# A change to a kernel

A Trainium2 kernel in raw Bass. Each change is traced through the code before it is run; then its result is given, and at the end why.

## The inputs

From the reference program:

~~~python
kernel_name = 'mk_adj_resnorm_d1_adj_r2_3b2b76'
_drawn_inputs = setup_inputs
def setup_inputs(seed: int=0):
    np.random.seed(seed)
    _w = jnp.asarray
    def _rec_inputs():
        import jax
        import jax.numpy as jnp
        _gk = jax.random.key(seed)
        x = -0.0002422 + 1 * jax.random.normal(jax.random.fold_in(_gk, 1), (128, 64, 512), jnp.float32)
        _a = jax.random.bernoulli(jax.random.fold_in(_gk, 2), 0.125, (128, 64, 64))
        _a = jnp.logical_or(_a, jnp.swapaxes(_a, -1, -2))
        _a = jnp.logical_or(_a, jnp.eye(64, dtype=bool))
        adj = _a.astype(jnp.int32)
        return (x, adj)
    x, adj = _rec_inputs()
    def _L0_gnn_setup():
        import jax, jax.numpy as jnp
        import numpy as np
        IN_DIM = 512
        OUT_DIM = 512
        BATCH = 128
        NUM_OBJS = 100
        key = jax.random.key(seed)
        k1, k2, k3, k4, k5 = jax.random.split(key, 5)
        stdv = 1.0 / np.sqrt(OUT_DIM)
        feature = jax.random.normal(k1, (BATCH, NUM_OBJS, IN_DIM), dtype=jnp.float32)
        graph = jax.random.randint(k2, (BATCH, NUM_OBJS, NUM_OBJS), 0, 2, dtype=jnp.int32)
        weight = jax.random.uniform(k3, (IN_DIM, OUT_DIM), dtype=jnp.float32, minval=-stdv, maxval=stdv)
        wq = jax.random.uniform(k4, (IN_DIM, OUT_DIM), dtype=jnp.float32, minval=-stdv, maxval=stdv)
        wk = jax.random.uniform(k5, (IN_DIM, OUT_DIM), dtype=jnp.float32, minval=-stdv, maxval=stdv)
        return {'feature': feature, 'graph': graph, 'weight': weight, 'wq': wq, 'wk': wk}
    _L0_gnn_all = _L0_gnn_setup()
    _L0_gnn_in = {k: v for k, v in _L0_gnn_all.items() if k in ('weight', 'wq', 'wk')}
    del _L0_gnn_all
    return {'x': x, 'adj': adj, 'L0_gnn_weight': _L0_gnn_in['weight'], 'L0_gnn_wq': _L0_gnn_in['wq'], 'L0_gnn_wk': _L0_gnn_in['wk']}
def setup_inputs(seed=0):
    import zlib
    import numpy as np
    out = dict(_drawn_inputs(seed))
    spreads = {}
    factors = {}
    for name, (base, spread) in spreads.items():
        noise = np.random.default_rng([zlib.crc32(name.encode()), seed]).standard_normal(out[name].shape)
        drawn = base * np.exp(spread * noise) if base else spread * noise
        out[name] = jnp.asarray(drawn.astype(out[name].dtype))
    for name, factor in factors.items():
        out[name] = (out[name] * factor).astype(out[name].dtype)
    return out
~~~

## The kernel

This version passes the check below.

~~~python
from contextlib import ExitStack
import concourse.bass as bass
from concourse import mybir
ALU = mybir.AluOpType
ACT = mybir.ActivationFunctionType
AX_X = mybir.AxisListType.X
F32 = mybir.dt.float32
F32R = mybir.dt.float32r
I32 = mybir.dt.int32
P = 128
Q = 32
EPS = 1e-5
HIGH, LOW = 0, 1
def gnn_layer(nc: bass.Bass, x, adj, weight, wq, wk, out):
    B, N, D = x.shape
    C = D // P
    R = 4
    TB = P // N
    GB = R * TB
    ROWS = R * P
    G = B // GB
    H = C // 2
    assert D == 512 and N == 64 and B % (2 * GB) == 0 and ROWS == D and P // Q == C
    x_rows = x.rearrange("(g r b) n d -> g (b n) r d", r=R, b=TB)
    out_rows = out.rearrange("(g r b) n d -> g (b n) r d", r=R, b=TB)
    x_cols = x.rearrange("(g b) (k a) (q f) -> g q a (b k) f", b=GB, a=Q, f=P)
    wk_cols = wk.rearrange("(t j a) (q f) -> j q a t f", j=C, a=Q, f=P)
    w_rows = weight.rearrange("(q b e) d -> q e b d", q=C, e=Q)
    wq_rows = wq.rearrange("(j p) d -> p j d", p=P)
    adj_blocks = adj.rearrange("(r t) (k a) (h c) -> t h k a r c", t=TB, a=Q, c=Q)
    with ExitStack() as ctx:
        def sb(name, shape, dt=F32):
            return ctx.enter_context(nc.sbuf_tensor(name, shape, dt))
        def sem(name):
            return ctx.enter_context(nc.semaphore(name))
        w_split = sb("w_split", [P, C, 2, D], F32R)
        m_split = sb("m_split", [P, C, 2, D], F32R)
        xT = sb("xT", [P, 2, C, 2, ROWS], F32R)
        zT = sb("zT", [P, C, 2, ROWS], F32R)
        v = sb("v", [P, R, 2, D], F32R)
        blocks = sb("blocks", [P, 2, R, P], F32R)
        x_sb = sb("x_sb", [P, 2, R, D])
        x_quads = sb("x_quads", [P, ROWS // Q, P])
        halfT = sb("halfT", [P, 2, H, ROWS])
        y = sb("y", [P, 2, R, D])
        w_raw = x_sb[:, 1]
        wk_quads = y[:, 0].rearrange("p r (s f) -> p (r s) f", f=P)
        wq_raw = y[:, 1]
        wkT, wqT = xT[:, 1], zT[:]
        tileT = halfT[:].rearrange("p h b n -> p (h b n)").rearrange("p (r b n) -> p r b n", r=R, n=P)
        identity = sb("identity", [P, P])
        adj_sb = sb("adj_sb", [P, G * R, N], I32)
        linked = sb("linked", [P, R, N])
        mask = sb("mask", [P, R, N])
        logits = sb("logits", [P, R, N])
        neg_max = sb("neg_max", [P, R])
        total = sb("total", [P, R])
        inverse = sb("inverse", [P, R])
        probs = sb("probs", [P, R, N])
        stats = sb("stats", [P, R, 6])
        stats_end = sb("stats_end", [P, 2, 6])
        moments = sb("moments", [P, R, 2])
        var_eps = sb("var_eps", [P, R])
        rstd = sb("rstd", [P, R])
        mean_rstd = sb("mean_rstd", [P, R])
        shift = sb("shift", [P, R])
        eps = sb("eps", [P, R])
        minus_half = sb("minus_half", [P, R])
        minus_one = sb("minus_one", [P, R])
        product = [ctx.enter_context(nc.psum_tensor(f"product{i}", [P, D], F32)) for i in range(4)]
        raw_logits = ctx.enter_context(nc.psum_tensor("raw_logits", [P, R, 2, P], F32))
        attended = [ctx.enter_context(nc.psum_tensor(f"attended{i}", [P, D], F32)) for i in range(2)]
        x_quads_loaded, adj_loaded = sem("x_quads_loaded"), sem("adj_loaded")
        x_tile1_loaded, x_tiles23_loaded, x_tile0_loaded = sem("x_tile1_loaded"), sem("x_tiles23_loaded"), sem("x_tile0_loaded")
        w_loaded = [sem(f"w_loaded{h}") for h in range(2)]
        wq_loaded = [sem(f"wq_loaded{h}") for h in range(2)]
        wk_loaded = [sem(f"wk_loaded{j}") for j in range(4)]
        identity_ready = sem("identity_ready")
        tile_turned, tile_high, tile_low = sem("tile_turned"), sem("tile_high"), sem("tile_low")
        wq_turned, wq_high, wq_low = sem("wq_turned"), sem("wq_high"), sem("wq_low")
        wk_turned, wk_high, wk_low = sem("wk_turned"), sem("wk_high"), sem("wk_low")
        x_loaded = [sem("x_loaded0"), sem("x_loaded1")]
        stored = [sem("stored0"), sem("stored1")]
        blocks_cleared = sem("blocks_cleared")
        constants_ready = sem("constants_ready")
        turned = sem("turned")
        turned_high, turned_low = sem("turned_high"), sem("turned_low")
        w_high, w_low = sem("w_high"), sem("w_low")
        w_low_pool = sem("w_low_pool")
        m_ready, m_high, m_low = sem("m_ready"), sem("m_high"), sem("m_low")
        z_ready, z_high, z_low = sem("z_ready"), sem("z_high"), sem("z_low")
        v_ready, v_high, v_low = sem("v_ready"), sem("v_high"), sem("v_low")
        logits_ready = sem("logits_ready")
        folded = sem("folded")
        compared, mask_ready, masked = sem("compared"), sem("mask_ready"), sem("masked")
        max_ready, shifted = sem("max_ready"), sem("shifted")
        exp_ready, total_ready, inverse_ready = sem("exp_ready"), sem("total_ready"), sem("inverse_ready")
        probs_ready = sem("probs_ready")
        blocks_high, blocks_low = sem("blocks_high"), sem("blocks_low")
        out_ready = sem("out_ready")
        residual_added = sem("residual_added")
        stats_ready, moments_ready = sem("stats_ready"), sem("moments_ready")
        var_ready, rstd_ready, mean_ready = sem("var_ready"), sem("rstd_ready"), sem("mean_ready")
        shift_ready = sem("shift_ready")
        normalised, normalised_end = sem("normalised"), sem("normalised_end")
        def halves_before(g):
            return 2 * g - 2
        FIRST_TILES = (1, 2, 3, 0)
        WK_SLOTS = (1, 2, 3, 1)
        FIRST_UNITS = ((1, 0), (1, 1), (2, 0), (2, 1), (3, 0), (3, 1), (1, 2), (2, 2), (3, 2), (1, 3), (2, 3), (3, 3))
        TURN_WQ_AFTER = (3, 2)
        END_BANKS = (attended[0], attended[1], product[0], product[1], attended[0])
        END = R - 1
        END_V_BANKS = (product[R - 1], product[R - 2])
        HALF_ROWS = (slice(0, D // 2), slice(D // 2, D))
        m_banks = [raw_logits[:, 0:2].rearrange("p r s n -> p (r s n)"),
                   raw_logits[:, 2:4].rearrange("p r s n -> p (r s n)"), attended[0][:], attended[1][:]]
        def load_tiles(queue, quadrants, first, last, loaded):
            blocks_of = slice(first * C, (last + 1) * C)
            for q in quadrants:
                queue.dma_start(x_quads[q * Q:(q + 1) * Q, blocks_of], x_cols[0, q, :, blocks_of]).then_inc(loaded, 16)
        def load_w(queue, quadrants, h):
            for q in quadrants:
                queue.dma_start(w_raw[q * Q:(q + 1) * Q, h * H:(h + 1) * H],
                                w_rows[q, :, h * H:(h + 1) * H]).then_inc(w_loaded[h], 16)
        def load_front(queue, quadrants):
            load_tiles(queue, quadrants, 1, 1, x_tile1_loaded)
            load_w(queue, quadrants, 0)
        def turned_wq(j):
            return m_banks[j].rearrange("p (b k a) -> p b k a", b=C, a=Q)
        def wq_columns(j, s):
            return wqT[:, :, s].rearrange("p b (k q a) -> p b k q a", k=C, q=C)[:, :, :, j]
        def steps(engine, step):
            step(0, 0, 0, first=True)
            with engine.Fori(0, (G - 2) // 2) as i:
                step(2 * i + 1, i, 1)
                step(2 * i + 2, i + 1, 0)
            step(G - 1, (G - 1) // 2, 1, last=True)
        block = ctx.enter_context(nc.Block())
        @block.sync
        def _(sp):
            def load_quads(dst, src, loaded):
                for q in range(C):
                    sp.dma_start(dst[q * Q:(q + 1) * Q], src[q]).then_inc(loaded, 16)
            for slot in range(2):
                sp.sem_inc(stored[slot], 16)
            load_front(sp, (0, 1))
            load_tiles(sp, range(C), 2, 3, x_tiles23_loaded)
            load_w(sp, range(C), 1)
            load_quads(wk_quads[:, 0:C], wk_cols[0], wk_loaded[0])
            for h in range(2):
                sp.dma_start(wq_raw[:, h * H:(h + 1) * H], wq_rows[:, h * H:(h + 1) * H]).then_inc(wq_loaded[h], 16)
            for j in range(1, C):
                load_quads(wk_quads[:, C * j:C * j + C], wk_cols[j], wk_loaded[j])
            load_tiles(sp, range(C), 0, 0, x_tile0_loaded)
            for t in range(TB):
                for h in range(N // Q):
                    for k in range(N // Q):
                        sp.dma_start(adj_sb[(t * 2 + h) * Q:(t * 2 + h + 1) * Q, :, k * Q:(k + 1) * Q],
                                     adj_blocks[t, h, k]).then_inc(adj_loaded, 16)
            def store(g, slot):
                sp.wait_ge(normalised, R * (g + 1))
                sp.dma_start(out_rows[g], y[:, slot]).then_inc(stored[slot], 16)
            def step(g, half, slot, first=False, last=False):
                if not last:
                    if first:
                        sp.wait_ge(tile_turned, R)
                    else:
                        sp.wait_ge(turned, halves_before(g) + 2)
                    load_quads(x_quads[:], x_cols[g + 1], x_quads_loaded)
                if slot == 1 and not first:
                    sp.wait_ge(w_low, H)
                    sp.wait_ge(w_low_pool, C - H)
                sp.dma_start(x_sb[:, slot], x_rows[g]).then_inc(x_loaded[slot], 16)
                if not first:
                    store(g - 1, 1 - slot)
            steps(sp, step)
            for r in range(R):
                if r < END:
                    sp.wait_ge(normalised, R * (G - 1) + r + 1)
                else:
                    sp.wait_ge(normalised_end, 1)
                sp.dma_start(out_rows[G - 1, :, r], y[:, 1, r]).then_inc(stored[1], 16)
            sp.wait_ge(stored[0], 16 * (1 + G // 2))
            sp.wait_ge(stored[1], 16 * (G // 2 + R))
        @block.tensor
        def _(pe):
            def split_product(bank, stationary, moving, chunks=range(C)):
                for c in chunks:
                    for s, t in ((HIGH, HIGH), (HIGH, LOW), (LOW, HIGH)):
                        mm = nc.tensor.matmul(bank, stationary(c, s), moving(c, t),
                                              start=(c == 0 and s == t), stop=(c == C - 1 and s == LOW))
                return mm
            def z_chunk(slot, i):
                split_product(product[i][:], lambda c, s: m_split[:, c, s, i * P:(i + 1) * P],
                              lambda c, s: xT[:, slot, c, s, :]).then_inc(z_ready, 1)
            def v_tile(slot, r):
                split_product(product[r][:], lambda c, s: xT[:, slot, c, s, r * P:(r + 1) * P],
                              lambda c, s: w_split[:, c, s, :]).then_inc(v_ready, 1)
            def logits_of(g, slot):
                pe.wait_ge(z_low, C * g + C)
                for r in range(R):
                    rows = slice(r * P, (r + 1) * P)
                    for c in range(C):
                        nc.tensor.matmul(raw_logits[:, r], zT[:, c, HIGH, rows], xT[:, slot, c, :, rows],
                                         start=(c == 0), stop=False)
                        mm = nc.tensor.matmul(raw_logits[:, r, HIGH], zT[:, c, LOW, rows],
                                              xT[:, slot, c, HIGH, rows], start=False, stop=(c == C - 1))
                mm.then_inc(logits_ready, 1)
            def v_end_half(h):
                split_product(END_V_BANKS[h][:, HALF_ROWS[h]], lambda c, s: xT[:, 1, c, s, END * P:(END + 1) * P],
                              lambda c, s: w_split[:, c, s, HALF_ROWS[h]]).then_inc(v_ready, 1)
            def attend_end(r, n, cols=slice(0, D)):
                pe.wait_ge(v_low, R * (G - 1) + n)
                if n == R + 1:
                    pe.wait_ge(residual_added, R * (G - 1) + 1)
                if r == 0:
                    pe.wait_ge(blocks_high, 2 * G)
                    pe.wait_ge(blocks_low, 2 * G)
                for s, t in ((HIGH, HIGH), (HIGH, LOW), (LOW, HIGH)):
                    mm = nc.tensor.matmul(END_BANKS[n - 1][:, cols], blocks[:, s, r, :], v[:, r, t, cols],
                                          start=(s == t), stop=(s == LOW))
                mm.then_inc(out_ready, 1)
            def attend(g, r):
                if r == 0:
                    pe.wait_ge(v_low, R * g + R)
                if r == 0:
                    pe.wait_ge(blocks_high, 2 * g + 2)
                    pe.wait_ge(blocks_low, 2 * g + 2)
                if r >= 2:
                    pe.wait_ge(residual_added, R * g + r - 1)
                for s, t in ((HIGH, HIGH), (HIGH, LOW), (LOW, HIGH)):
                    mm = nc.tensor.matmul(attended[r % 2][:], blocks[:, s, r, :], v[:, r, t, :],
                                          start=(s == t), stop=(s == LOW))
                mm.then_inc(out_ready, 1)
            def turn_wq(j):
                pe.wait_ge(wq_loaded[j // H], 16)
                for b in range(C):
                    mm = nc.tensor.transpose(m_banks[j][:, b * P:(b + 1) * P],
                                             wq_raw[:, j].rearrange("p (o b) -> p b o", b=C)[:, b], identity[:])
                mm.then_inc(wq_turned, 1)
            def idle_products(n):
                for _ in range(n):
                    nc.tensor.matmul(product[0][:], blocks[:, HIGH, 0, :],
                                     blocks[:, HIGH].rearrange("p r n -> p (r n)"), start=True, stop=True)
            pe.wait_ge(blocks_cleared, 1)
            idle_products(16)
            for r, c in FIRST_UNITS:
                if c == 0:
                    pe.wait_ge(tile_low, r)
                if c < H:
                    pe.wait_ge(w_low, c + 1)
                else:
                    pe.wait_ge(w_low_pool, c - H + 1)
                mm = split_product(product[r][:], lambda c, s: xT[:, 0, c, s, r * P:(r + 1) * P],
                                   lambda c, s: w_split[:, c, s, :], chunks=[c])
                if c == C - 1:
                    mm.then_inc(v_ready, 1)
                if (r, c) == TURN_WQ_AFTER:
                    pe.wait_ge(identity_ready, 2)
                    for j in range(C):
                        turn_wq(j)
            pe.wait_ge(wq_low, C)
            for j in range(C):
                pe.wait_ge(wk_low, j + 1)
                split_product(m_banks[j], lambda c, s: wkT[:, c, s, j * P:(j + 1) * P],
                              lambda c, s: wqT[:, c, s, :]).then_inc(m_ready, 1)
            pe.wait_ge(tile_low, R)
            def step(g, half, slot, first=False, last=False):
                if not first:
                    pe.wait_ge(turned_low, halves_before(g) + 2)
                for i in range(C):
                    if not first:
                        pe.wait_ge(v_low, R * g - R + i + 1)
                    elif i > 0:
                        pe.wait_ge(v_low, i)
                    if first and i == 0:
                        for c in range(C):
                            pe.wait_ge(m_low, c + 1)
                            mm = split_product(product[0][:], lambda c, s: m_split[:, c, s, 0:P],
                                               lambda c, s: xT[:, 0, c, s, :], chunks=[c])
                        mm.then_inc(z_ready, 1)
                    else:
                        z_chunk(slot, i)
                    if not first and i in (1, 2):
                        attend(g - 1, 2 * i - 2)
                        attend(g - 1, 2 * i - 1)
                if last:
                    end_of(g, slot)
                    return
                for r in range(1 if first else R):
                    pe.wait_ge(z_low, C * g + r + 1)
                    v_tile(slot, r)
                    if r == 0:
                        logits_of(g, slot)
                if first:
                    pe.wait_ge(v_low, R)
            def end_of(g, slot):
                pe.wait_ge(z_low, C * g + 1)
                for h in range(2):
                    mm = split_product(product[0][:], lambda c, s: xT[:, slot, c, s, 0:P],
                                       lambda c, s: w_split[:, c, s, :], chunks=range(h * H, (h + 1) * H))
                    if h == 0:
                        logits_of(g, slot)
                mm.then_inc(v_ready, 1)
                for r in range(1, END):
                    v_tile(slot, r)
                attend_end(0, 1)
                attend_end(1, 2)
                v_end_half(0)
                attend_end(2, 3)
                v_end_half(1)
                for h in range(2):
                    attend_end(END, R + h, HALF_ROWS[h])
            steps(pe, step)
        @block.scalar
        def _(act):
            def turn_high(u, s, h, dst):
                act.wait_ge(turned, u + 1)
                nc.scalar.copy(dst[:, h * H:(h + 1) * H, HIGH, :], halfT[:, s]).then_inc(turned_high, 1)
            def tile_part(r, n):
                act.wait_ge(tile_turned, n + 1)
                nc.scalar.copy(xT[:, 0, :, HIGH, r * P:(r + 1) * P], tileT[:, r]).then_inc(tile_high, 1)
            def wq_part(j):
                act.wait_ge(wq_turned, j + 1)
                nc.scalar.copy(wq_columns(j, HIGH), turned_wq(j)).then_inc(wq_high, 1)
            def wk_part(j):
                act.wait_ge(wk_turned, j + 1)
                nc.scalar.copy(wkT[:, :, HIGH, j * P:(j + 1) * P], tileT[:, WK_SLOTS[j]]).then_inc(wk_high, 1)
            def w_part(c):
                act.wait_ge(w_loaded[c // H], 16 * C)
                nc.scalar.copy(w_split[:, c, HIGH, :], w_raw[:, c, :]).then_inc(w_high, 1)
            def m_part(j):
                act.wait_ge(m_ready, j + 1)
                nc.scalar.copy(m_split[:, j, HIGH, :], m_banks[j]).then_inc(m_high, 1)
            def z_part(g, i):
                act.wait_ge(z_ready, C * g + i + 1)
                nc.scalar.copy(zT[:, i, HIGH, :], product[i][:]).then_inc(z_high, 1)
            def v_part(g, r, n=None):
                act.wait_ge(v_ready, R * g + (r if n is None else n) + 1)
                nc.scalar.copy(v[:, r, HIGH, :], product[r][:]).then_inc(v_high, 1)
            def v_end_part(h):
                act.wait_ge(v_ready, R * G + h)
                nc.scalar.copy(v[:, END, HIGH, HALF_ROWS[h]], END_V_BANKS[h][:, HALF_ROWS[h]]).then_inc(v_high, 1)
            def normalise_tile(slot, r):
                nc.scalar.activation(y[:, slot, r, :], y[:, slot, r, :], ACT.Identity, bias=shift[:, r:r + 1],
                                     scale=rstd[:, r:r + 1]).then_inc(normalised, 1)
            def normalise(g, slot):
                act.wait_ge(shift_ready, g + 1)
                for r in range(R):
                    normalise_tile(slot, r)
            load_front(act, (2, 3))
            tile_part(1, 0)
            w_part(0)
            w_part(1)
            tile_part(2, 1)
            tile_part(3, 2)
            w_part(2)
            w_part(3)
            wq_part(0)
            wk_part(0)
            for j in range(1, C):
                wq_part(j)
            v_part(0, FIRST_TILES[0], 0)
            wk_part(1)
            v_part(0, FIRST_TILES[1], 1)
            v_part(0, FIRST_TILES[2], 2)
            wk_part(2)
            wk_part(3)
            tile_part(0, 3)
            for j in range(C):
                m_part(j)
            def step(g, half, slot, first=False, last=False):
                if not first:
                    act.wait_ge(logits_ready, g)
                    act.wait_ge(v_ready, R * g)
                for i in range(C):
                    z_part(g, i)
                    if not last and i in (1, 2):
                        turn_high(halves_before(g + 1) + i - 1, i - 1, i - 1, xT[:, 1 - slot])
                if not first:
                    normalise(g - 1, 1 - slot)
                    act.wait_ge(out_ready, R * g)
                    v_part(g, 0)
                    if not last:
                        v_part(g, 1)
                else:
                    v_part(g, FIRST_TILES[3], 3)
                act.wait_ge(shifted, g + 1)
                nc.scalar.activation(logits[:], logits[:], ACT.Exp).then_inc(exp_ready, 1)
                if not first and not last:
                    v_part(g, 2)
                elif first:
                    act.wait_ge(blocks_cleared, 1)
                act.wait_ge(probs_ready, g + 1)
                for t in range(TB):
                    nc.scalar.copy(blocks[t * N:(t + 1) * N, HIGH, :, t * N:(t + 1) * N],
                                   probs[t * N:(t + 1) * N]).then_inc(blocks_high, 1)
                if last:
                    v_part(g, 1)
                    v_part(g, 2)
                    v_end_part(0)
                    v_end_part(1)
                elif not first:
                    v_part(g, 3)
            steps(act, step)
            for r in range(END):
                act.wait_ge(shift_ready, G + r)
                normalise_tile(1, r)
        @block.vector
        def _(dve):
            def turn(u, h, src, first=False):
                if not first:
                    dve.wait_ge(turned_low, u - 1)
                nc.vector.transpose(halfT[:, h].rearrange("p b (k a) -> p b k a", a=Q),
                                    src.rearrange("p k (b c) -> p b k c", c=Q)[:, h * H:(h + 1) * H]).then_inc(turned, 1)
            def turn_tile(r, loaded):
                dve.wait_ge(loaded, 16 * C)
                nc.vector.transpose(tileT[:, r].rearrange("p b (k a) -> p b k a", a=Q),
                                    x_quads[:, C * r:C * r + C].rearrange("p k (b c) -> p b k c", c=Q)
                                    ).then_inc(tile_turned, 1)
            def tile_part(r, n):
                dve.wait_ge(tile_high, n + 1)
                rows = slice(r * P, (r + 1) * P)
                nc.vector.tensor_tensor(xT[:, 0, :, LOW, rows], tileT[:, r], xT[:, 0, :, HIGH, rows].bitcast(F32),
                                        ALU.subtract).then_inc(tile_low, 1)
            def wq_part(j):
                dve.wait_ge(wq_high, j + 1)
                nc.vector.tensor_tensor(wq_columns(j, LOW), turned_wq(j), wq_columns(j, HIGH).bitcast(F32),
                                        ALU.subtract).then_inc(wq_low, 1)
            def turn_wk(j):
                if j < C - 1:
                    dve.wait_ge(tile_low, WK_SLOTS[j])
                else:
                    dve.wait_ge(wk_low, 1)
                dve.wait_ge(wk_loaded[j], 16 * C)
                nc.vector.transpose(tileT[:, WK_SLOTS[j]].rearrange("p b (k a) -> p b k a", a=Q),
                                    wk_quads[:, C * j:C * j + C].rearrange("p k (c b) -> p b k c", c=Q)
                                    ).then_inc(wk_turned, 1)
            def wk_part(j):
                dve.wait_ge(wk_high, j + 1)
                cols = slice(j * P, (j + 1) * P)
                nc.vector.tensor_tensor(wkT[:, :, LOW, cols], tileT[:, WK_SLOTS[j]],
                                        wkT[:, :, HIGH, cols].bitcast(F32), ALU.subtract).then_inc(wk_low, 1)
            def low_part(split, whole):
                return nc.vector.tensor_tensor(split[:, LOW, :], whole, split[:, HIGH, :].bitcast(F32), ALU.subtract)
            def m_part(j):
                dve.wait_ge(m_high, j + 1)
                low_part(m_split[:, j], m_banks[j]).then_inc(m_low, 1)
            def w_part(c):
                dve.wait_ge(w_high, c + 1)
                low_part(w_split[:, c], w_raw[:, c, :]).then_inc(w_low, 1)
            def z_part(g, i):
                dve.wait_ge(z_high, C * g + i + 1)
                low_part(zT[:, i], product[i][:]).then_inc(z_low, 1)
            def v_part(g, r, n=None):
                dve.wait_ge(v_high, R * g + (r if n is None else n) + 1)
                low_part(v[:, r], product[r][:]).then_inc(v_low, 1)
            def add_residual(g, slot, r):
                dve.wait_ge(out_ready, R * g + r + 1)
                nc.vector.tensor_tensor(y[:, slot, r, :], attended[r % 2][:], x_sb[:, slot, r, :],
                                        ALU.add).then_inc(residual_added, 1)
            def take_stats(g, slot, r):
                dve.wait_ge(residual_added, R * g + r + 1)
                nc.vector.bn_stats(stats[:, r, :], y[:, slot, r, :]).then_inc(stats_ready, 1)
            def v_end_part(h):
                dve.wait_ge(v_high, R * G + h)
                nc.vector.tensor_tensor(v[:, END, LOW, HALF_ROWS[h]], END_V_BANKS[h][:, HALF_ROWS[h]],
                                        v[:, END, HIGH, HALF_ROWS[h]].bitcast(F32), ALU.subtract).then_inc(v_low, 1)
            def add_residual_end(r, n, cols=slice(0, D)):
                dve.wait_ge(out_ready, R * (G - 1) + n)
                nc.vector.tensor_tensor(y[:, 1, r, cols], END_BANKS[n - 1][:, cols], x_sb[:, 1, r, cols],
                                        ALU.add).then_inc(residual_added, 1)
            def aggregate_end(r):
                dve.wait_ge(stats_ready, R * (G - 1) + r + 1)
                aggregate([r])
            def residual_pair(g, slot, r):
                for tile in (r, r + 1):
                    add_residual(g, slot, tile)
                for tile in (r, r + 1):
                    take_stats(g, slot, tile)
            def aggregate(tiles):
                for r in tiles:
                    nc.vector.bn_aggr(moments[:, r, :], stats[:, r, :]).then_inc(moments_ready, 1)
            def make_mask(g):
                nc.vector.tensor_scalar(linked[:], adj_sb[:, bass.ts(g, R)], 0.0, None,
                                        ALU.not_equal).then_inc(compared, 1)
                dve.wait_ge(compared, g + 1)
                nc.vector.transpose(mask[:].rearrange("m r n -> m (r n)"),
                                    linked[:].rearrange("m r n -> m (r n)")).then_inc(mask_ready, 1)
            def fold_and_mask(g):
                dve.wait_ge(logits_ready, g + 1)
                for t in range(TB):
                    nc.vector.tensor_reduce(logits[t * N:(t + 1) * N],
                                            raw_logits[t * N:(t + 1) * N].rearrange("p r s n -> p r n s")
                                            [:, :, t * N:(t + 1) * N], AX_X, ALU.add).then_inc(folded, 1)
                dve.wait_ge(folded, 2 * g + 2)
                dve.wait_ge(mask_ready, g + 1)
                nc.vector.scalar_tensor_tensor(out=logits[:], in0=logits[:], scalar=0.0, in1=mask[:],
                                               op0=ALU.max, op1=ALU.mult).then_inc(masked, 1)
            def subtract_max(g):
                dve.wait_ge(masked, g + 1)
                nc.vector.tensor_reduce(neg_max[:], logits[:], AX_X, ALU.max, negate=True).then_inc(max_ready, 1)
                dve.wait_ge(max_ready, g + 1)
                nc.vector.tensor_tensor(logits[:], logits[:], neg_max[:].unsqueeze(2).broadcast_to([P, R, N]),
                                        ALU.add).then_inc(shifted, 1)
            def softmax(g, first):
                dve.wait_ge(exp_ready, g + 1)
                nc.vector.tensor_reduce(total[:], logits[:], AX_X, ALU.add).then_inc(total_ready, 1)
                dve.wait_ge(total_ready, g + 1)
                nc.vector.reciprocal(inverse[:], total[:]).then_inc(inverse_ready, 1)
                if not first:
                    dve.wait_ge(blocks_high, 2 * g)
                dve.wait_ge(inverse_ready, g + 1)
                nc.vector.tensor_tensor(probs[:], logits[:], inverse[:].unsqueeze(2).broadcast_to([P, R, N]),
                                        ALU.mult).then_inc(probs_ready, 1)
            def blocks_part(g):
                dve.wait_ge(probs_ready, g + 1)
                for t in range(TB):
                    dve.wait_ge(blocks_high, 2 * g + t + 1)
                    place = slice(t * N, (t + 1) * N)
                    nc.vector.tensor_tensor(blocks[place, LOW, :, place], probs[place],
                                            blocks[place, HIGH, :, place].bitcast(F32),
                                            ALU.subtract).then_inc(blocks_low, 1)
            turn_tile(1, x_tile1_loaded)
            tile_part(1, 0)
            w_part(0)
            w_part(1)
            turn_tile(2, x_tiles23_loaded)
            turn_tile(3, x_tiles23_loaded)
            tile_part(2, 1)
            tile_part(3, 2)
            turn_wk(0)
            wq_part(0)
            wk_part(0)
            for j in range(1, C):
                wq_part(j)
            turn_wk(1)
            v_part(0, FIRST_TILES[0], 0)
            wk_part(1)
            turn_wk(2)
            v_part(0, FIRST_TILES[1], 1)
            wk_part(2)
            turn_wk(3)
            v_part(0, FIRST_TILES[2], 2)
            wk_part(3)
            turn_tile(0, x_tile0_loaded)
            tile_part(0, 3)
            for j in range(C):
                m_part(j)
            dve.wait_ge(adj_loaded, 16 * 8)
            def step(g, half, slot, first=False, last=False):
                u = halves_before(g + 1)
                z_part(g, 0)
                if not last:
                    dve.wait_ge(x_quads_loaded, 16 * C * (g + 1))
                    if first:
                        dve.wait_ge(tile_low, R)
                        dve.wait_ge(wk_low, C)
                    turn(u, 0, x_quads[:], first)
                z_part(g, 1)
                if not first:
                    dve.wait_ge(stored[1 - slot], 16 * (half + slot))
                    dve.wait_ge(x_loaded[1 - slot], 16 * (half + slot))
                    residual_pair(g - 1, 1 - slot, 0)
                if not last:
                    turn(u + 1, 1, x_quads[:], first)
                if last:
                    make_mask(g)
                z_part(g, 2)
                if not first:
                    residual_pair(g - 1, 1 - slot, 2)
                    dve.wait_ge(stats_ready, R * g)
                z_part(g, 3)
                if not first:
                    aggregate(range(R))
                if last:
                    fold_and_mask(g)
                    subtract_max(g)
                    softmax(g, first)
                    v_part(g, 0)
                    blocks_part(g)
                    v_part(g, 1)
                    return
                make_mask(g)
                if first:
                    v_part(g, FIRST_TILES[3], 3)
                else:
                    v_part(g, 0)
                fold_and_mask(g)
                subtract_max(g)
                if not first:
                    v_part(g, 1)
                softmax(g, first)
                if not first:
                    v_part(g, 2)
                blocks_part(g)
                if not first:
                    v_part(g, 3)
            steps(dve, step)
            dve.wait_ge(stored[1], 16 * (G // 2))
            dve.wait_ge(x_loaded[1], 16 * (G // 2))
            add_residual_end(0, 1)
            v_part(G - 1, 2)
            add_residual_end(1, 2)
            take_stats(G - 1, 1, 0)
            v_end_part(0)
            aggregate_end(0)
            take_stats(G - 1, 1, 1)
            add_residual_end(2, 3)
            aggregate_end(1)
            v_end_part(1)
            take_stats(G - 1, 1, 2)
            add_residual_end(END, R, HALF_ROWS[0])
            aggregate_end(2)
            for h in range(2):
                if h == 1:
                    add_residual_end(END, R + 1, HALF_ROWS[1])
                dve.wait_ge(residual_added, R * G + h)
                nc.vector.bn_stats(stats_end[:, h, :], y[:, 1, END, HALF_ROWS[h]]).then_inc(stats_ready, 1)
            dve.wait_ge(stats_ready, R * G + 1)
            nc.vector.bn_aggr(moments[:, END, :], stats_end[:]).then_inc(moments_ready, 1)
            dve.wait_ge(moments_ready, R * G)
            dve.wait_ge(rstd_ready, G + END)
            nc.vector.tensor_scalar(y[:, 1, END, :], y[:, 1, END, :], moments[:, END, 0:1], rstd[:, END:R],
                                    ALU.subtract, ALU.mult).then_inc(normalised_end, 1)
        @block.gpsimd
        def _(pool):
            nc.gpsimd.memset(blocks[:].bitcast(F32), 0.0).then_inc(blocks_cleared, 1)
            nc.gpsimd.memset(identity[:], 1.0).then_inc(identity_ready, 1)
            pool.wait_ge(identity_ready, 1)
            nc.gpsimd.affine_select(identity[:], identity[:], pattern=[[-1, P]], compare_op=ALU.is_equal, fill=0.0,
                                    base=0, channel_multiplier=1).then_inc(identity_ready, 1)
            for constant, value in ((eps, EPS), (minus_half, -0.5), (minus_one, -1.0)):
                nc.gpsimd.memset(constant[:], value).then_inc(constants_ready, 1)
            pool.wait_ge(constants_ready, 3)
            for c in range(H, C):
                pool.wait_ge(w_high, c + 1)
                nc.gpsimd.tensor_tensor(w_split[:, c, LOW, :], w_raw[:, c, :], w_split[:, c, HIGH, :].bitcast(F32),
                                        ALU.subtract).then_inc(w_low_pool, 1)
            def turn_low(u, h, slot):
                pool.wait_ge(turned_high, u + 1)
                nc.gpsimd.tensor_tensor(xT[:, slot, h * H:(h + 1) * H, LOW, :], halfT[:, h],
                                        xT[:, slot, h * H:(h + 1) * H, HIGH, :].bitcast(F32),
                                        ALU.subtract).then_inc(turned_low, 1)
            def scale_of(n, tiles):
                nc.gpsimd.tensor_tensor(var_eps[:, tiles], moments[:, tiles, 1], eps[:, tiles],
                                        ALU.add).then_inc(var_ready, 1)
                pool.wait_ge(var_ready, n)
                nc.gpsimd.tensor_tensor(rstd[:, tiles], var_eps[:, tiles], minus_half[:, tiles],
                                        ALU.pow).then_inc(rstd_ready, 1)
            def scale_and_shift(n, tiles):
                scale_of(n, tiles)
                pool.wait_ge(rstd_ready, n)
                nc.gpsimd.tensor_tensor(mean_rstd[:, tiles], moments[:, tiles, 0], rstd[:, tiles],
                                        ALU.mult).then_inc(mean_ready, 1)
                pool.wait_ge(mean_ready, n)
                nc.gpsimd.tensor_tensor(shift[:, tiles], mean_rstd[:, tiles], minus_one[:, tiles],
                                        ALU.mult).then_inc(shift_ready, 1)
            def step(g, half, slot, first=False, last=False):
                if not last:
                    turn_low(halves_before(g + 1), 0, 1 - slot)
                    turn_low(halves_before(g + 1) + 1, 1, 1 - slot)
                if not first:
                    pool.wait_ge(moments_ready, R * g)
                    pool.wait_ge(v_high, R * g - R + 1)
                    scale_and_shift(g, slice(0, R))
            steps(pool, step)
            for r in range(R):
                pool.wait_ge(moments_ready, R * (G - 1) + r + 1)
                if r == 0:
                    pool.wait_ge(v_high, R * (G - 1) + 1)
                if r < END:
                    scale_and_shift(G + r, slice(r, r + 1))
                else:
                    scale_of(G + r, slice(r, r + 1))
_INS = ["x", "adj", "L0_gnn_weight", "L0_gnn_wq", "L0_gnn_wk"]
def kernel(**inputs):
    import numpy as _np
    import concourse.bacc as _bacc
    from concourse import mybir as _mybir
    from concourse.bass_utils import run_bass_kernel_spmd as _run
    nc = _bacc.Bacc("TRN2", target_bir_lowering=False, num_devices=1)
    arrays, args = {}, []
    for name in _INS:
        a = _np.ascontiguousarray(inputs[name])
        arrays[f"in_{name}"] = a
        args.append(nc.dram_tensor(f"in_{name}", a.shape, _mybir.dt.from_np(a.dtype), kind="ExternalInput").ap())
    result = nc.dram_tensor("out", inputs["x"].shape, _mybir.dt.from_np(_np.dtype("float32")),
                            kind="ExternalOutput").ap()
    gnn_layer(nc, *args, result)
    return _run(nc, [arrays], core_ids=[0]).results[0]["out"]
~~~

## The check

Each version is built for the chip and then run in the instruction-level simulator with its race detector on. The run must end, and the outputs must be finite and agree with the reference within bounds. A version can fail by a data race, a semaphore race, a deadlock, NaN or inf, wrong values, a read of memory that it has not written, or a refusal by the build. The simulator fills memory that was never written with NaN and refuses most reads of bytes that still belong to an earlier tile.

## Change 1, to the kernel above

~~~diff
--- before.py
+++ after.py
@@ -39,6 +39,8 @@
         zT = sb("zT", [P, C, 2, ROWS], F32R)
         v = sb("v", [P, R, 2, D], F32R)
         blocks = sb("blocks", [P, 2, R, P], F32R)
+        mixed = sb("mixed", [P, R, P], F32R)
+        lows = sb("lows", [P, R, D])
         x_sb = sb("x_sb", [P, 2, R, D])
         x_quads = sb("x_quads", [P, ROWS // Q, P])
         halfT = sb("halfT", [P, 2, H, ROWS])
@@ -70,6 +72,9 @@
         product = [ctx.enter_context(nc.psum_tensor(f"product{i}", [P, D], F32)) for i in range(4)]
         raw_logits = ctx.enter_context(nc.psum_tensor("raw_logits", [P, R, 2, P], F32))
         attended = [ctx.enter_context(nc.psum_tensor(f"attended{i}", [P, D], F32)) for i in range(2)]
+        raw_banks = [raw_logits[:, 2 * k:2 * k + 2].rearrange("p r s n -> p (r s n)") for k in range(2)]
+        ATTENDED = ((attended[0][:], attended[1][:]), raw_banks, raw_banks, (attended[0][:], attended[1][:]))
+        own, other = [slice(t * N, (t + 1) * N) for t in range(TB)], [slice((1 - t) * N, (2 - t) * N) for t in range(TB)]
         x_quads_loaded, adj_loaded = sem("x_quads_loaded"), sem("adj_loaded")
         x_tile1_loaded, x_tiles23_loaded, x_tile0_loaded = sem("x_tile1_loaded"), sem("x_tiles23_loaded"), sem("x_tile0_loaded")
         w_loaded = [sem(f"w_loaded{h}") for h in range(2)]
@@ -98,6 +103,7 @@
         probs_ready = sem("probs_ready")
         blocks_high, blocks_low = sem("blocks_high"), sem("blocks_low")
         out_ready = sem("out_ready")
+        main_added, lows_kept = sem("main_added"), sem("lows_kept")
         residual_added = sem("residual_added")
         stats_ready, moments_ready = sem("stats_ready"), sem("moments_ready")
         var_ready, rstd_ready, mean_ready = sem("var_ready"), sem("rstd_ready"), sem("mean_ready")
@@ -197,8 +203,11 @@
             def v_tile(slot, r):
                 split_product(product[r][:], lambda c, s: xT[:, slot, c, s, r * P:(r + 1) * P],
                               lambda c, s: w_split[:, c, s, :]).then_inc(v_ready, 1)
-            def logits_of(g, slot):
+            def logits_of(g, slot, first=False):
                 pe.wait_ge(z_low, C * g + C)
+                if not first:
+                    pe.wait_ge(main_added, TB * (R * g + 3))
+                    pe.wait_ge(lows_kept, TB * (R * g + 3))
                 for r in range(R):
                     rows = slice(r * P, (r + 1) * P)
                     for c in range(C):
@@ -217,6 +226,8 @@
                 if r == 0:
                     pe.wait_ge(blocks_high, 2 * G)
                     pe.wait_ge(blocks_low, 2 * G)
+                    pe.wait_ge(main_added, TB * R * G)
+                    pe.wait_ge(lows_kept, TB * R * G)
                 for s, t in ((HIGH, HIGH), (HIGH, LOW), (LOW, HIGH)):
                     mm = nc.tensor.matmul(END_BANKS[n - 1][:, cols], blocks[:, s, r, :], v[:, r, t, cols],
                                           start=(s == t), stop=(s == LOW))
@@ -224,14 +235,17 @@
             def attend(g, r):
                 if r == 0:
                     pe.wait_ge(v_low, R * g + R)
-                if r == 0:
                     pe.wait_ge(blocks_high, 2 * g + 2)
                     pe.wait_ge(blocks_low, 2 * g + 2)
-                if r >= 2:
-                    pe.wait_ge(residual_added, R * g + r - 1)
-                for s, t in ((HIGH, HIGH), (HIGH, LOW), (LOW, HIGH)):
-                    mm = nc.tensor.matmul(attended[r % 2][:], blocks[:, s, r, :], v[:, r, t, :],
-                                          start=(s == t), stop=(s == LOW))
+                    pe.wait_ge(main_added, TB * (R * g + R))
+                    pe.wait_ge(lows_kept, TB * (R * g + R))
+                elif r >= 2:
+                    pe.wait_ge(main_added, TB * (R * g + R + 4 - r))
+                    pe.wait_ge(lows_kept, TB * (R * g + R + 4 - r))
+                for s in (HIGH, LOW):
+                    for t in range(TB):
+                        mm = nc.tensor.matmul(ATTENDED[r][t], mixed[own[t], r, :], v[own[t], r, s, :],
+                                              start=(s == HIGH), stop=(s == LOW))
                 mm.then_inc(out_ready, 1)
             def turn_wq(j):
                 pe.wait_ge(wq_loaded[j // H], 16)
@@ -282,9 +296,9 @@
                         mm.then_inc(z_ready, 1)
                     else:
                         z_chunk(slot, i)
-                    if not first and i in (1, 2):
-                        attend(g - 1, 2 * i - 2)
-                        attend(g - 1, 2 * i - 1)
+                    if not first and i in (1, 3):
+                        attend(g - 1, i - 1)
+                        attend(g - 1, i)
                 if last:
                     end_of(g, slot)
                     return
@@ -292,7 +306,7 @@
                     pe.wait_ge(z_low, C * g + r + 1)
                     v_tile(slot, r)
                     if r == 0:
-                        logits_of(g, slot)
+                        logits_of(g, slot, first)
                 if first:
                     pe.wait_ge(v_low, R)
             def end_of(g, slot):
@@ -342,6 +356,10 @@
             def v_end_part(h):
                 act.wait_ge(v_ready, R * G + h)
                 nc.scalar.copy(v[:, END, HIGH, HALF_ROWS[h]], END_V_BANKS[h][:, HALF_ROWS[h]]).then_inc(v_high, 1)
+            def keep_lows(g, r):
+                act.wait_ge(out_ready, R * g + r + 1)
+                for t in range(TB):
+                    nc.scalar.copy(lows[own[t], r, :], ATTENDED[r][t][other[t]]).then_inc(lows_kept, 1)
             def normalise_tile(slot, r):
                 nc.scalar.activation(y[:, slot, r, :], y[:, slot, r, :], ACT.Identity, bias=shift[:, r:r + 1],
                                      scale=rstd[:, r:r + 1]).then_inc(normalised, 1)
@@ -376,12 +394,14 @@
                     act.wait_ge(v_ready, R * g)
                 for i in range(C):
                     z_part(g, i)
+                    if not first and i in (1, 3):
+                        keep_lows(g - 1, i - 1)
+                        keep_lows(g - 1, i)
                     if not last and i in (1, 2):
                         turn_high(halves_before(g + 1) + i - 1, i - 1, i - 1, xT[:, 1 - slot])
                 if not first:
+                    v_part(g, 0)
                     normalise(g - 1, 1 - slot)
-                    act.wait_ge(out_ready, R * g)
-                    v_part(g, 0)
                     if not last:
                         v_part(g, 1)
                 else:
@@ -394,8 +414,8 @@
                     act.wait_ge(blocks_cleared, 1)
                 act.wait_ge(probs_ready, g + 1)
                 for t in range(TB):
-                    nc.scalar.copy(blocks[t * N:(t + 1) * N, HIGH, :, t * N:(t + 1) * N],
-                                   probs[t * N:(t + 1) * N]).then_inc(blocks_high, 1)
+                    nc.scalar.copy(blocks[own[t], HIGH, :, own[t]] if last else mixed[own[t], :, own[t]],
+                                   probs[own[t]]).then_inc(blocks_high, 1)
                 if last:
                     v_part(g, 1)
                     v_part(g, 2)
@@ -458,8 +478,9 @@
                 low_part(v[:, r], product[r][:]).then_inc(v_low, 1)
             def add_residual(g, slot, r):
                 dve.wait_ge(out_ready, R * g + r + 1)
-                nc.vector.tensor_tensor(y[:, slot, r, :], attended[r % 2][:], x_sb[:, slot, r, :],
-                                        ALU.add).then_inc(residual_added, 1)
+                for t in range(TB):
+                    nc.vector.tensor_tensor(y[own[t], slot, r, :], ATTENDED[r][t][own[t]], x_sb[own[t], slot, r, :],
+                                            ALU.add).then_inc(main_added, 1)
             def take_stats(g, slot, r):
                 dve.wait_ge(residual_added, R * g + r + 1)
                 nc.vector.bn_stats(stats[:, r, :], y[:, slot, r, :]).then_inc(stats_ready, 1)
@@ -474,11 +495,6 @@
             def aggregate_end(r):
                 dve.wait_ge(stats_ready, R * (G - 1) + r + 1)
                 aggregate([r])
-            def residual_pair(g, slot, r):
-                for tile in (r, r + 1):
-                    add_residual(g, slot, tile)
-                for tile in (r, r + 1):
-                    take_stats(g, slot, tile)
             def aggregate(tiles):
                 for r in tiles:
                     nc.vector.bn_aggr(moments[:, r, :], stats[:, r, :]).then_inc(moments_ready, 1)
@@ -514,14 +530,13 @@
                 dve.wait_ge(inverse_ready, g + 1)
                 nc.vector.tensor_tensor(probs[:], logits[:], inverse[:].unsqueeze(2).broadcast_to([P, R, N]),
                                         ALU.mult).then_inc(probs_ready, 1)
-            def blocks_part(g):
+            def blocks_part(g, last=False):
                 dve.wait_ge(probs_ready, g + 1)
                 for t in range(TB):
                     dve.wait_ge(blocks_high, 2 * g + t + 1)
-                    place = slice(t * N, (t + 1) * N)
-                    nc.vector.tensor_tensor(blocks[place, LOW, :, place], probs[place],
-                                            blocks[place, HIGH, :, place].bitcast(F32),
-                                            ALU.subtract).then_inc(blocks_low, 1)
+                    high, low = ((blocks[own[t], HIGH, :, own[t]], blocks[own[t], LOW, :, own[t]]) if last else
+                                 (mixed[own[t], :, own[t]], mixed[own[t], :, other[t]]))
+                    nc.vector.tensor_tensor(low, probs[own[t]], high.bitcast(F32), ALU.subtract).then_inc(blocks_low, 1)
             turn_tile(1, x_tile1_loaded)
             tile_part(1, 0)
             w_part(0)
@@ -549,6 +564,8 @@
             for j in range(C):
                 m_part(j)
             dve.wait_ge(adj_loaded, 16 * 8)
+            dve.sem_inc(main_added, TB * R)
+            dve.sem_inc(lows_kept, TB * R)
             def step(g, half, slot, first=False, last=False):
                 u = halves_before(g + 1)
                 z_part(g, 0)
@@ -562,16 +579,28 @@
                 if not first:
                     dve.wait_ge(stored[1 - slot], 16 * (half + slot))
                     dve.wait_ge(x_loaded[1 - slot], 16 * (half + slot))
-                    residual_pair(g - 1, 1 - slot, 0)
+                    for r in (0, 1):
+                        add_residual(g - 1, 1 - slot, r)
+                z_part(g, 2)
                 if not last:
                     turn(u + 1, 1, x_quads[:], first)
-                if last:
-                    make_mask(g)
-                z_part(g, 2)
-                if not first:
-                    residual_pair(g - 1, 1 - slot, 2)
+                if not first:
+                    for r in (0, 1):
+                        take_stats(g - 1, 1 - slot, r)
+                z_part(g, 3)
+                if not first:
+                    for r in (2, 3):
+                        add_residual(g - 1, 1 - slot, r)
+                if not last:
+                    if first:
+                        v_part(g, FIRST_TILES[3], 3)
+                    else:
+                        v_part(g, 0)
+                if not first:
+                    for r in (2, 3):
+                        take_stats(g - 1, 1 - slot, r)
                     dve.wait_ge(stats_ready, R * g)
-                z_part(g, 3)
+                make_mask(g)
                 if not first:
                     aggregate(range(R))
                 if last:
@@ -579,14 +608,9 @@
                     subtract_max(g)
                     softmax(g, first)
                     v_part(g, 0)
-                    blocks_part(g)
+                    blocks_part(g, last)
                     v_part(g, 1)
                     return
-                make_mask(g)
-                if first:
-                    v_part(g, FIRST_TILES[3], 3)
-                else:
-                    v_part(g, 0)
                 fold_and_mask(g)
                 subtract_max(g)
                 if not first:
@@ -657,19 +681,29 @@
                 pool.wait_ge(mean_ready, n)
                 nc.gpsimd.tensor_tensor(shift[:, tiles], mean_rstd[:, tiles], minus_one[:, tiles],
                                         ALU.mult).then_inc(shift_ready, 1)
+            def add_lows(g, slot, r):
+                pool.wait_ge(main_added, TB * (R * g + R + r + 1))
+                pool.wait_ge(lows_kept, TB * (R * g + R + r + 1))
+                nc.gpsimd.tensor_tensor(y[:, slot, r, :], y[:, slot, r, :], lows[:, r, :],
+                                        ALU.add).then_inc(residual_added, 1)
             def step(g, half, slot, first=False, last=False):
+                if not first:
+                    for r in (0, 1):
+                        add_lows(g - 1, 1 - slot, r)
                 if not last:
                     turn_low(halves_before(g + 1), 0, 1 - slot)
                     turn_low(halves_before(g + 1) + 1, 1, 1 - slot)
                 if not first:
+                    for r in (2, 3):
+                        add_lows(g - 1, 1 - slot, r)
                     pool.wait_ge(moments_ready, R * g)
-                    pool.wait_ge(v_high, R * g - R + 1)
+                    pool.wait_ge(v_high, R * g - R + 2)
                     scale_and_shift(g, slice(0, R))
             steps(pool, step)
             for r in range(R):
                 pool.wait_ge(moments_ready, R * (G - 1) + r + 1)
                 if r == 0:
-                    pool.wait_ge(v_high, R * (G - 1) + 1)
+                    pool.wait_ge(v_high, R * (G - 1) + 2)
                 if r < END:
                     scale_and_shift(G + r, slice(r, r + 1))
                 else:
~~~

### Trace

1. The hunks, in order:
   - New SBUF `mixed` [P,R,P] F32R and `lows` [P,R,D].
   - `raw_banks` views of `raw_logits`, and the `ATTENDED` table: attended pair for r=0 and 3, raw pair for r=1 and 2. Slices `own` and `other`.
   - New semaphores `main_added` and `lows_kept`.
   - `logits_of` and `attend_end` gain waits on both. `attend` becomes K=64 products into two banks, run after z chunks 1 and 3.
   - ScalarE: `keep_lows` is added, `v_part(g, 0)` moves before `normalise`, and probabilities go to `mixed` except in the last group.
   - VectorE: `add_residual` is split in halves, the pair helper is removed, the step is reordered, and two `sem_inc` of 8 are added.
   - GpSimd: `add_lows` now increments `residual_added`, and the `v_high` thresholds rise by one.

2. Space and sizes. B=128, GB=8, G=16, R=4, TB=2. Seven buffers of 16384 bytes, `xT` 32768, `x_quads` and `halfT` 16384 together, `blocks` 4096, and about 5 KiB of small ones come to some 173000 bytes. Adding 2048 + 8192 gives about 183000, far under 208 KiB. `raw_logits[:, 2k:2k+2]` is 512 fp32, exactly one bank, so PSUM stays at 8 banks.

3. Arithmetic. For t=0, `mixed[0:64, r, 0:64]` holds the high part and `[0:64, r, 64:128]` the low part. The product with `v[0:64, r, s]` puts high·v in output rows 0-63 and low·v in rows 64-127. `ATTENDED[r][t][own[t]]` goes to `y`, and `[other[t]]` goes to `lows[own[t]]`. For t=1 the halves mirror. The sum is (high+low)(vh+vl), one small term more than before. Is any byte of `mixed` unwritten? The ScalarE copy fills `own`, and the VectorE subtract fills `other`, with no gap left for NaN.

4. Are the operands legal? Stationary and moving operands both start at partition 0 or 64 with 64 rows, and the output covers 128 partitions. The two row tiles go to different banks, and each bank always gets the same t within `attend`, so two row tiles never write one bank. `start=(s == HIGH)` opens each bank's group once. The ScalarE copy reads PSUM 64-127 and writes SBUF 0-63, taking each operand's partitions from its own dim 0. Each VectorE add has one PSUM input. `add_lows` touches only SBUF.

5. Bank conflict: ScalarE `keep_lows` and VectorE `add_residual` may read one bank together. In bank t, VectorE reads `own[t]` and ScalarE `other[t]`, which are separate pairs of quadrants. The Trainium skill's PSUM page says that different quadrants of one bank may be accessed at once. No clash.

6. Counts for `attend`. After the initial 8, `main_added` is 8+8g before group g.
   - `attend(g,0)` waits 2(4g+4) = 8g+8: all earlier groups.
   - r=2 waits 2(4g+6) = 8g+12: tiles 0 and 1 read, so the raw pair is free.
   - r=3 waits 8g+10: tile 0 read, so the attended pair is free.
   - r=1 has no wait of its own. The raw banks were last read by `fold_and_mask(g)`, and `blocks_low` 2g+2 at r=0 comes after `folded`.

   `lows_kept` follows the same numbers, in ScalarE order 0,1,2,3.

7. `logits_of(g)` waits 2(4g+3) = 8g+6. Group g-1 starts from 8g, so this is three tiles, and the raw pair last served r=2. The first step skips the wait, as `m_part` read the raw banks before `z_ready`. `attend_end(0,1)` waits 8·16 = 128, which is 8 plus 15 groups of 8. Reachable.

8. Is `dve.sem_inc(lows_kept, 8)` unordered with ScalarE's increments? The first `keep_lows` needs `out_ready` 1, which needs `attend(0,0)`, which waits for `lows_kept` 8. The initial increment must come first. `residual_added` changes producer from GpSimd to VectorE at the end. VectorE's `take_stats(14, .., 3)` has waited for 60, all of GpSimd's, before its own first increment. No wait can be met by the wrong one.

9. Deadlock, middle step g.
   - TensorE: z0, z1, attend 0, 1, z2, z3, attend 2, 3, v0, logits, v1..v3.
   - ScalarE: z0, z1, keep 0, 1, turn_high, z2, turn_high, z3, keep 2, 3, v0, normalise.
   - VectorE: z0, turn, z1, add 0, 1, z2, turn, stats 0, 1, z3, add 2, 3, v0, stats 2, 3, mask, aggregate, fold.
   - GpSimd: lows 0, 1, turn_low twice, lows 2, 3, scale.

   ScalarE's second `turn_high` wants the turn that follows VectorE z2, whose high part ScalarE has already made. VectorE stats 0, 1 want GpSimd lows 0, 1, which want keep 0, 1: issued earlier. Attend 2 wants keep and add 0, 1: issued. VectorE v0 wants ScalarE v0, now ahead of `normalise`, while `normalise` wants the aggregate after it. The old order would close a cycle; the moved line breaks it.

10. First and last steps. At g=0 there is no attend; VectorE runs z2, turn, z3, v_part, mask, and ScalarE's second turn_high again needs only z2 and the turn. At g=15 VectorE skips early v_part and reaches fold, whose logits need z_low 64 and three tiles added. ScalarE waits for v_ready 61 after logits, then normalises, then waits for `shifted`. No loop is found.

11. Removed wait: `act.wait_ge(out_ready, R * g)`. It protected `v` and the probability blocks. `keep_lows(g-1, 3)` waits for exactly R·(g-1)+4 = R·g before `v_part(g, 0)`, and VectorE's add 3 does the same before the low halves.

12. Does moving v0 before `normalise` expose `rstd` and `shift` to GpSimd? `scale_and_shift(g)` now waits `v_high` R·g-R+2, the second v copy of group g-1, issued after `normalise(g-2)`. At the tail, 4·15+2 is `v_part(15, 1)`, also after `normalise(14)`. For `moments`, VectorE's `v_part(g-1, 1)` sees the same copy before the next aggregate.

13. Overwrites of `lows`: `keep_lows(g, r)` follows `normalise(g-1)`, which waits for `shift_ready`, which GpSimd gives after all four `add_lows`. `y` is rewritten only after `stored`. `x_sb[slot]` is reloaded after the earlier `store`, whose `normalised` follows stats, `residual_added` and `main_added`.

14. `blocks` now keeps its zeros until group 15, and its diagonal is written there for `attend_end`. The warm-up products' reads precede that by many waits. `make_mask` moves within VectorE and keeps its `compared` wait; `mask` was last read before `masked` of the previous step.

15. Weighing: every new count matches, and each removed wait has a successor. The riskiest access is the reuse of the raw banks between attention and logits, closed by `pe.wait_ge(main_added, TB * (R * g + 3))` and its `lows_kept` twin. Some risk remains in how the builder takes half-height F32R products at partition 64, on which the Trainium skill gives no prohibition. The forecast is that it passes.

Verdict before the run: it passes the check (chance of passing: 86 in 100).

### Result

The version passed the check. It also gave the right result on a Trainium2 chip.

## Why change 1 passed

A near version deadlocked:

~~~text
DeadlockException: Deadlock detected!
simulate(): machine quiescent with 42 timeline(s) still parked — deadlock:
  core 0 I-1191: parked on SemWait { wait: SyncWait { sync_type: semaphore, id: 166, ant_name: Some("shift_ready"), wait_mode: sem_ge_reg, wait_value: None, wait_reg: Some("Activation_tmp_1136") }, receive_overhead_ns: 8 }
  core 0 I-1511: parked on SemWait { wait: SyncWait { sync_type: semaphore, id: 142, ant_name: Some("v_high"), wait_mode: sem_ge_reg, wait_value: None, wait_reg: Some("DVE_tmp_1438") }, receive_overhead_ns: 7 }
[cut]
~~~

From that version to this one:

~~~diff
--- before.py
+++ after.py
@@ -401,7 +401,6 @@
                         turn_high(halves_before(g + 1) + i - 1, i - 1, i - 1, xT[:, 1 - slot])
                 if not first:
+                    v_part(g, 0)
                     normalise(g - 1, 1 - slot)
-                    act.wait_ge(out_ready, R * g)
-                    v_part(g, 0)
                     if not last:
                         v_part(g, 1)
@@ -589,6 +588,4 @@
                     for r in (0, 1):
                         take_stats(g - 1, 1 - slot, r)
-                if last:
-                    make_mask(g)
                 z_part(g, 3)
                 if not first:
@@ -596,5 +593,4 @@
                         add_residual(g - 1, 1 - slot, r)
                 if not last:
-                    make_mask(g)
                     if first:
                         v_part(g, FIRST_TILES[3], 3)
@@ -605,4 +601,5 @@
                         take_stats(g - 1, 1 - slot, r)
                     dve.wait_ge(stats_ready, R * g)
+                make_mask(g)
                 if not first:
                     aggregate(range(R))
@@ -701,5 +698,5 @@
                         add_lows(g - 1, 1 - slot, r)
                     pool.wait_ge(moments_ready, R * g)
-                    pool.wait_ge(v_high, R * g - R + 1)
+                    pool.wait_ge(v_high, R * g - R + 2)
                     scale_and_shift(g, slice(0, R))
             steps(pool, step)
@@ -707,5 +704,5 @@
                 pool.wait_ge(moments_ready, R * (G - 1) + r + 1)
                 if r == 0:
-                    pool.wait_ge(v_high, R * (G - 1) + 1)
+                    pool.wait_ge(v_high, R * (G - 1) + 2)
                 if r < END:
                     scale_and_shift(G + r, slice(r, r + 1))
~~~

The place that could most easily have broken is VectorE's new order. In every middle step `v_part(g, 0)` stands before `take_stats` of tiles 2 and 3 and before `aggregate(range(R))`. It waits for `v_high`, which ScalarE gives.

In the near version ScalarE ran `normalise(g - 1, 1 - slot)` first, and that waits for `shift_ready`. `shift_ready` needs GpSimd's `scale_and_shift`, which waits for `moments_ready`, which VectorE gives only after `v_part(g, 0)`. That is a cycle. The message shows both ends: I-1191 parked on `shift_ready` with an `Activation_tmp_1136` register, and I-1511 parked on `v_high` with a `DVE_tmp_1438` register. The register waits fit the loop body, likely its first trip.

Here `v_part(g, 0)` precedes `normalise`, so `v_high` arrives without `shift_ready`. The rule comes from the code: each engine's block runs in order, and the waits must not close a loop.

The move weakens one proof. `v_high` at R·g-R+1 no longer shows that `normalise(g-2)` is over, so that wait by itself no longer guards `rstd` and `shift`. The order still follows by a longer way: `moments_ready` R·g comes after VectorE's own `v_part(g-1, 1)`, which waited for the ScalarE copy behind `normalise(g-2)`. `pool.wait_ge(v_high, R * g - R + 2)` and its tail twin restore the direct proof, since `v_part(g-1, 1)` follows that `normalise`. The move with the old thresholds was not run.

The trace in hindsight. The forecast was right. Step 9 decided it: it wrote out the four queues and named the very cycle of the near version, "The old order would close a cycle". Step 12 added the matching threshold: 4·15+2 = 62 is `v_part(15, 1)`, after `normalise(14)`. Recounted and correct: 8g+8, 8g+12 and 8g+10 in `attend`, 8g+6 in `logits_of`, 128 in `attend_end`, 60 for `residual_added`. Step 15 left open how the builder takes half-height F32R products at partition 64; the build and the chip run settle that.

To carry over. When work on one engine is moved ahead of a statistic that another engine's chain needs, write out every engine's queue for a middle step and look for a cycle. When a copy is moved across the work whose end its semaphore proved, recount each wait that relied on it.
